# A change to a kernel

A Trainium2 kernel in raw Bass. Each change is traced through the code before it is run; then its result is given, and at the end why.

## The inputs

From the reference program:

~~~python
kernel_name = 'mk_cond_resid_d4_seqx_r8_055f47'
~~~

The reference program's inputs, by name, type and shape:

~~~text
x: float32 [8, 128, 512]
itok_B_2_6: int32 [8]
itok_B_1_7: int32 [8]
itok_B_0_23: int32 [8]
itok_Bx16_0_63: int32 [8, 16]
itok_B_207_1644: int32 [8]
L0_cond_W_gate: float32 [1376, 512]
L0_cond_W_up: float32 [1376, 512]
L0_cond_W_down: float32 [512, 1376]
L0_cond_A_gate: float32 [1, 16, 16, 512]
L0_cond_B_gate: float32 [1, 16, 1376, 16]
L0_cond_A_up: float32 [1, 16, 16, 512]
L0_cond_B_up: float32 [1, 16, 1376, 16]
L0_cond_A_down: float32 [1, 16, 16, 1376]
L0_cond_B_down: float32 [1, 16, 512, 16]
L1_cond_weight: float32 [512, 512]
L1_cond_bias: float32 [512]
L1_cond_lora_a_weights: float32 [8, 16, 512]
L1_cond_lora_b_weights: float32 [8, 512, 16]
L1_cond_scaling_factors: float32 [8]
L2_cond_W: float32 [512, 512]
L2_cond_b: float32 [512]
L2_cond_lora_As: float32 [32, 512, 16]
L2_cond_lora_Bs: float32 [32, 16, 512]
L3_cond_Wq: float32 [4096, 512]
L3_cond_Wk: float32 [1024, 512]
L3_cond_Wv: float32 [1024, 512]
L3_cond_Wo: float32 [512, 4096]
L3_cond_q_norm_w: float32 [128]
L3_cond_k_norm_w: float32 [128]
L3_cond_k_cache: float32 [64, 32, 8, 128]
L3_cond_v_cache: float32 [64, 32, 8, 128]
~~~

## The kernel

This version passes the check below. Parts that the changes do not touch are left out, as marked.

~~~python
from contextlib import ExitStack
import numpy as np
import concourse.bass as bass
from concourse import mybir
F32 = mybir.dt.float32
F32R = mybir.dt.float32r
I32 = mybir.dt.int32
ALU = mybir.AluOpType
ACT = mybir.ActivationFunctionType
AX = mybir.AxisListType
P = 128
B, S, H = 8, 128, 512
KT = H // P
# ... lines 14 to 20 left out
BLK = 4
NT = B * S
TB = BLK * S
D, HQ, HK = 128, 32, 8
# ... lines 25 to 28 left out
NK = L + S
# ... lines 30 to 42 left out
    def __init__(self, sem, base=0):
        self.sem, self.base, self.n = sem, base, 0
# ... lines 45 to 49 left out
def build_program(nc, a):
    x, out = a["x"], a["out"]
    x_scratch = nc.dram_tensor("x3_transposed", [B, P, 2 * KT * S], F32).ap()
    rope_scratch = nc.dram_tensor("rope_tables", [B, P, 4 * D], F32).ap()
    ctx = ExitStack()
    with ctx:
        def sem(name):
            return ctx.enter_context(nc.semaphore(name))
        def tensor(scope, name, shape, dt=F32):
            return scope.enter_context(nc.sbuf_tensor(name, shape, dt))
        bank = [ctx.enter_context(nc.psum_tensor(f"bank{i}", [P, 512], F32)) for i in range(2)]
        wide = [ctx.enter_context(nc.psum_tensor(f"wide{i}", [P, 1024], F32)) for i in range(2)]
        tail = [ctx.enter_context(nc.psum_tensor(f"tail{i}", [P, 512], F32)) for i in range(2)]
# ... lines 63 to 96 left out
        xT = tensor(w012, "xT", [P, KT, NT])
        xh = tensor(w012, "xh", [P, 2, KT, NT], F32R)
# ... lines 99 to 111 left out
        x_tok = tensor(w012, "x_tokens", [P, B, H])
# ... lines 113 to 128 left out
        w12_raw = flat(w_raw[:, :, :, :], "s w h").rearrange("p (t h) -> p t h", t=KT)
        w1T = flat(wT[:, :, :, :, :, :], "s w i k c").rearrange("p (i k o) -> p i k o", i=2, k=KT)
        w2T = flat(down_ring[:, :, :, :, :], "t s i n").rearrange("p (i k o) -> p i k o", i=2, k=KT)
        tg_hl, tu_hl = (flat(down_ring[:, t], "s i n").rearrange("p (i n) -> p i n", i=2) for t in range(2))
        early = arena[:, :]
        NB = FSUB * B * R
        ag_raw, au_raw = early[:, 0:H], early[:, H:2 * H]
        bgu_raw = [early[:, 2 * H + i * NB:2 * H + (i + 1) * NB].rearrange("p (b c) -> p b c", b=B) for i in range(2)]
        bgu_perm = [early[:, 2 * H + (2 + i) * NB:2 * H + (3 + i) * NB].rearrange("p (j c) -> p j c", j=FSUB) for i in range(2)]
        late = x_tok[:, :, :].rearrange("p b h -> p (b h)")
        NO = OSUB * B * R
        ad_raw, a1_raw = late[:, 0:F], late[:, F:F + H]
        bo_raw = [late[:, F + H + i * NO:F + H + (i + 1) * NO].rearrange("p (b c) -> p b c", b=B) for i in range(2)]
        bo_perm = [late[:, F + H + (2 + i) * NO:F + H + (3 + i) * NO].rearrange("p (j c) -> p j c", j=OSUB) for i in range(2)]
        w_raw3 = arena[:, 0:HP * H].rearrange("p (t h) -> p t h", t=HP)
        wkv_raw = arena[:, HP * H:(HP + 2 * G) * H].rearrange("p (t h) -> p t h", t=2 * G)
        pr_flat = arena[:, (HP + 2 * G) * H:(HP + 2 * G) * H + HP * NK]
        pr = pr_flat.rearrange("p (h k) -> p h k", h=HP)
        rope_all = pr_flat[:, 0:B * 4 * D].rearrange("p (b i j d) -> p b i j d", b=B, i=2, j=2)
        trig_in = silu[:, :, :].rearrange("p g (b d) -> p g b d", b=B)
        trig_out = flat(wd_raw[:, :, :, :], "s t c").rearrange("p (g b d) -> p g b d", g=2, b=B)
        s_in = sem("norm_weights_loaded")
        s_w = sem("pair_weights_loaded")
        s_trig = sem("angles_ready")
        s_sincos = sem("sines_ready")
        s_ropemade = sem("rope_tables_made")
# ... lines 155 to 161 stand in the diff
        s_ag, s_au, s_ad, s_a1 = (sem(f"{n}_rows_gathered") for n in ("ag", "au", "ad", "a1"))
        s_bgu = [sem(f"b_{n}_rows_gathered") for n in ("gate", "up")]
        s_bo = [sem(f"b_{n}_rows_gathered") for n in ("down", "1")]
        s_bias = sem("biases_loaded")
        s_perm = sem("b_gate_up_rows_in_order")
        s_permo = sem("b_rows_in_order")
        s_l2 = sem("layer2_adapters_gathered")
        s_xlo = sem("x_low_part_ready")
        s_tf = sem("lora_rows_full")
        s_mask = sem("lora_rows_masked")
        s_thi = sem("masked_rows_high_part_ready")
        s_tlo = sem("masked_rows_low_part_ready")
        s_ring = sem("b_columns_high_part_ready")
        s_ringlo = sem("b_columns_low_part_ready")
        s_hi = sem("weights_high_part_ready012")
        s_gu = sem("gate_up_full")
        s_si = sem("silu_ready")
        s_act = sem("act_ready")
        s_ah = sem("act_high_part_ready")
        s_al = sem("act_low_part_ready")
        s_d = sem("down_tile_used")
        s_grp = sem("layer_out_full")
        s_x1 = sem("x_updated")
        s_xh = sem("x_updated_high_part")
        s_xl = sem("x_updated_low_part")
        s_xs = sem("x_stored")
        m_full = [sem(f"bank_full{i}") for i in range(2)]
        m_free = [sem(f"bank_free{i}") for i in range(2)]
        NLOOP = (FT - 5) // 2
        class Uses:
# ... lines 192 to 195 left out
            def take(self, i):
                self.n[i] += 1
                return self.value(i)
        def in_steps(eng, uses, step, prepare, use, between=None, first=None):
# ... lines 200 to 204 left out
            with eng.Fori(0, NLOOP) as i:
                uses.loop = [i * n for n in step]
# ... lines 207 to 209 left out
            uses.loop = [0, 0, 0]
            uses.n = [n + (NLOOP - 1) * m for n, m in zip(uses.n, step)]
# ... lines 212 to 222 left out
        def half(c):
            return slice(c * TB, (c + 1) * TB)
# ... lines 225 to 229 left out
        early_jobs = [((s_ag, 16), [ag_raw[:, k * P:(k + 1) * P] for k in range(KT)], P, P, agT[:, :, :]),
                      ((s_au, 16), [au_raw[:, k * P:(k + 1) * P] for k in range(KT)], P, P, auT[:, :, :])]
# ... lines 232 to 237 left out
            late_jobs += spread((s_permo, i + 1), bo_perm[i], P, OSUB, t[:, :])
        def copy_jobs(eng, copy, which, uses, jobs):
            for i, (_, pieces, n, cols, dst) in enumerate(jobs):
                v = uses.take(i % 2)
                if i % 2 == which:
                    eng.wait_ge(m_full[which], v)
                    src = bank[which][0:n, 0:len(pieces) * P].rearrange("p (t c) -> p t c", c=P)
                    copy(dst, src[:, :, 0:cols]).then_inc(m_free[which], 1)
        def w12_dst(w, t):
            return w[:, :, :, t * P:(t + 1) * P]
        def gate_tile(name, j):
            return a[name][j * P:j * P + rows(j), :] if isinstance(j, int) else a[name][bass.ds(j * P, P), :]
        def down_tile(j):
            w = a["L0_cond_W_down"]
            return (w[:, j * P:j * P + rows(j)] if isinstance(j, int) else w[:, bass.ds(j * P, P)]).rearrange("(t p) f -> p t f", p=P)
        def load_gate_up(eng, j, buf):
            n = rows(j)
            for w, name in enumerate(("L0_cond_W_gate", "L0_cond_W_up")):
                eng.dma_start(w_raw[0:n, buf, w, :], gate_tile(name, j)).then_inc(s_wr[buf], 16)
        def back_uses(i):
            n = i % 2
            jobs = early_jobs, gate_up_jobs, late_jobs
            return (2 * KT // 2 + sum(len(j[n::2]) for j in jobs) + FT + 2 * len(range(n, FT, 2)) + 2 * (KT // 2) + i // 2 + 1)
        def load_down(eng, j, buf):
            eng.dma_start(wd_raw[:, buf, :, 0:rows(j)], down_tile(j)).then_inc(s_wdr[buf], 16)
        with nc.Block() as block:
# ... lines 264 to 271 stand in the diff
                    load_down(sp, j, j)
                sp.dma_start(normw[:, 0, :], a["L3_cond_q_norm_w"].rearrange("(o d) -> o d", o=1).to_broadcast([P, D])).then_inc(s_in, 16)
                sp.dma_start(normw[:, 1, :], a["L3_cond_k_norm_w"].rearrange("(o d) -> o d", o=1).to_broadcast([P, D])).then_inc(s_in, 16)
                sp.dma_start(freq[:, :], a["inv_freq"].rearrange("(o d) -> o d", o=1).to_broadcast([P, D // 2])).then_inc(s_in, 16)
                sp.wait_ge(s_ropemade, 1)
                sp.dma_start(rope_scratch.rearrange("b p n -> p b n"), rope_all.rearrange("p b i j d -> p b (i j d)")).then_inc(s_ropest, 16)
                for c in range(2):
                    sp.wait_ge(s_xl, 2 * 2 * KT + (c + 1) * KT)
                    for i in range(c * BLK, (c + 1) * BLK):
                        sp.dma_start(x_scratch[i].rearrange("p (t c) -> p t c", t=2 * KT),
                                     xh[:, :, :, i * S:(i + 1) * S].rearrange("p i k c -> p (i k) c").bitcast(F32)).then_inc(s_xs, 16)
                    for i in range(c * BLK, (c + 1) * BLK):
                        sp.wait_ge(m_free[i % 2], back_uses(i))
                        sp.dma_start(out[i], x_tok[:, i, :]).then_inc(s_init, 16)
                sp.wait_ge(s_ropest, 16)
            @block.gpsimd
            def _(pool):
                nc.gpsimd.memset(ident[:, :], 0.0).then_inc(s_const, 1)
                nc.gpsimd.memset(hot16[:, :], 1.0).then_inc(s_const, 1)
                nc.gpsimd.memset(hot32[:, :], 1.0).then_inc(s_const, 1)
                nc.gpsimd.iota(lane[:, :], [[0, 1]], base=0, channel_multiplier=1).then_inc(s_const, 1)
                pool.wait_ge(s_const, 4)
                nc.gpsimd.affine_select(ident[:, :], ident[:, :], [[-1, P]], ALU.not_equal, 1.0, base=0,
                                        channel_multiplier=1).then_inc(s_const, 1)
                nc.gpsimd.affine_select(hot16[:, :], hot16[:, :], [[-R, B]], ALU.is_ge, 0.0, base=0,
                                        channel_multiplier=1).then_inc(s_const, 1)
                nc.gpsimd.affine_select(hot32[:, :], hot32[:, :], [[-PSIZE, P // PSIZE]], ALU.is_ge, 0.0, base=0,
                                        channel_multiplier=1).then_inc(s_const, 1)
                pool.wait_ge(s_const, 7)
                nc.gpsimd.affine_select(hot16[:, :], hot16[:, :], [[R, B]], ALU.is_ge, 0.0, base=R - 1,
                                        channel_multiplier=-1).then_inc(s_const, 1)
                nc.gpsimd.affine_select(hot32[:, :], hot32[:, :], [[PSIZE, P // PSIZE]], ALU.is_ge, 0.0, base=PSIZE - 1,
                                        channel_multiplier=-1).then_inc(s_const, 1)
                def gather(dst, index, src, done):
                    nc.gpsimd.indirect_dma_start(
                        dst, None, src, bass.IndirectOffsetOnAxis(ap=index, axis=0)).then_inc(done, 16)
                pool.wait_ge(s_rows, 1)
                gather(ag_raw, row_r[:, 0:1], a["L0_cond_A_gate"].rearrange("l a r h -> (l a r) h"), s_ag)
                gather(au_raw, row_r[:, 0:1], a["L0_cond_A_up"].rearrange("l a r h -> (l a r) h"), s_au)
                for i, name in enumerate(("L0_cond_B_gate", "L0_cond_B_up")):
                    for b in range(B):
                        gather(bgu_raw[i][0:FPART, b, :], row_f[0:FPART, b:b + 1],
                               a[name].rearrange("l a (p j) r -> (l a p) (j r)", j=FSUB), s_bgu[i])
                for i in range(2):
                    pool.wait_ge(m_full[i], KT)
                gather(ad_raw, row_r[:, 0:1], a["L0_cond_A_down"].rearrange("l a r h -> (l a r) h"), s_ad)
                gather(a1_raw, row_r[:, 1:2], a["L1_cond_lora_a_weights"].rearrange("a r h -> (a r) h"), s_a1)
                gather(scale1[:, :], own_slot[:, :], a["L1_cond_scaling_factors"].rearrange("(a o) -> a o", o=1), s_scale)
                for i, (index, src) in enumerate(((row_d, a["L0_cond_B_down"].rearrange("l a (p j) r -> (l a p) (j r)", j=OSUB)),
                                                  (row_o, a["L1_cond_lora_b_weights"].rearrange("a (p j) r -> (a p) (j r)", j=OSUB)))):
                    for b in range(B):
                        gather(bo_raw[i][:, b, :], index[:, b:b + 1], src, s_bo[i])
                for i in range(2):
                    pool.wait_ge(s_bo[i], 16 * B)
                    nc.gpsimd.tensor_copy(bo_perm[i].rearrange("p j (b r) -> p b j r", r=R),
                                          bo_raw[i].rearrange("p b (j r) -> p b j r", r=R)).then_inc(s_permo, 1)
                gather(b2T[:, :], row_r[:, 2:3], a["L2_cond_lora_Bs"].rearrange("a r o -> (a r) o"), s_l2)
                for b in range(B):
                    for k in range(KT):
                        gather(a2T[:, k, b, :], row_i[:, b, k:k + 1], a["L2_cond_lora_As"].rearrange("a i r -> (a i) r"), s_l2)
                pool.wait_ge(s_d, 2 * FT)
                load_projections(nc, a, 0, w_raw3, wkv_raw, s_w)
            @block.tensor
            def _(pe):
                uses = Uses()
                def begin(i):
                    v = uses.value(i)
                    if not (isinstance(v, int) and v == 0):
                        pe.wait_ge(m_free[i], v)
                def fill(i, pieces, n, cols):
                    begin(i)
                    for c, piece in enumerate(pieces):
                        m = piece.shape[0]
                        last = nc.tensor.transpose(bank[i][0:n, c * P:c * P + cols], piece, ident[0:m, 0:m])
                    uses.take(i)
                    last.then_inc(m_full[i], 1)
                def jobs_of(jobs):
                    for i, (wait, pieces, n, cols, _) in enumerate(jobs):
                        pe.wait_ge(*wait)
                        fill(i % 2, pieces, n, cols)
                def lora_rows(aT, c, t, masked):
                    if masked:
                        pe.wait_ge(s_mask, masked)
                    for k in range(KT):
                        last = nc.tensor.matmul(tail[t][:, :], aT(k), xT[:, k, half(c)], start=(k == 0), stop=(k == KT - 1))
                    last.then_inc(s_tf, 1)
                def both_parts(out, w, rhs, start, stop=False):
                    for w_part, r_part in ((0, 0), (0, 1), (1, 0)):
                        last = nc.tensor.matmul(out, w(w_part), rhs(r_part), start=(start and w_part + r_part == 0),
# ... lines 361 to 378 stand in the diff
                    for w in range(2):
                        fill(w, [w_raw[0:n, buf, w, k * P:(k + 1) * P] for k in range(KT)], P, n)
                def gate_use(j, buf):
                    n = rows(j)
                    if isinstance(j, int) and j == FT - 1:
                        begin(0)
                        begin(1)
                    pe.wait_ge(s_ringlo, j + 1)
                    for c in range(2):
                        if not isinstance(j, int) or j:
                            pe.wait_ge(s_act, j * 2 + (c - 1))
                        for w, t in enumerate((tg_hl, tu_hl)):
                            out = wide[c][0:n, w * TB:(w + 1) * TB]
                            for k in range(KT):
                                both_parts(out, lambda i: wT[:, buf, w, i, k, 0:n], lambda i: xh[:, i, k, half(c)], k == 0)
                            if isinstance(j, int) and j == 0:
                                pe.wait_ge(s_tlo, 2 * c + w + 1)
                            last = both_parts(out, lambda i: b_ring[:, buf, w, i, 0:n], lambda i: t[:, i, half(c)], False, True)
                        last.then_inc(s_gu, 1)
                in_steps(pe, uses, GATE_STEP, gate_prepare, gate_use, lambda: jobs_of(late_jobs))
                def w12_jobs(i, tiles):
                    pe.wait_ge(s_w12[i], 16)
                    for t in tiles:
                        fill(t % 2, [w12_raw[:, t, k * P:(k + 1) * P] for k in range(KT)], P, P)
                for c in range(2):
                    def down_prepare(j, buf):
                        n = rows(j)
                        pe.wait_ge(s_wdr[buf], (j - buf) * 8 + (c * (FT // 2 + 1 - buf) + 1) * 16)
                        fill(buf, [wd_raw[:, buf, t, 0:n] for t in range(KT)], n, P)
                    def down_use(j, buf):
# ... lines 409 to 415 left out
                        pe.wait_ge(m_free[buf], uses.value(buf))
# ... lines 417 to 423 left out
                    in_steps(pe, uses, DOWN_STEP, down_prepare, down_use)
# ... lines 425 to 430 left out
                    for h in range(KT):
                        nc.tensor.matmul(quarter(h), bdT[:, h * P:(h + 1) * P], tg[:, half(c)], start=False, stop=True).then_inc(s_grp, 1)
                    w12_jobs(c, (0, 1) if c else (2, 3))
                def to_tokens(c):
                    pe.wait_ge(s_x1, 2 * 2 * KT + (c + 1) * KT)
                    for i in range(c * BLK, (c + 1) * BLK):
                        fill(i % 2, [xT[:, k, i * S:(i + 1) * S] for k in range(KT)], P, P)
                for n, (aT, w, bT, t) in enumerate(((lambda k: a1T[:, k, :], w1T, b1T, tu),
                                                    (lambda k: a2T[:, k].rearrange("p b r -> p (b r)"), w2T, b2T, tg))):
                    if n:
                        pe.wait_ge(s_l2, 16 * (1 + B * KT))
                        begin(0)
                        begin(1)
                    for c in range(2):
# ... lines 445 to 447 left out
                            lora_rows(aT, c, c, 5 + 2 * n + c)
                        pe.wait_ge(s_xl, done)
                        for h in range(KT):
                            pe.wait_ge(s_x1, done + h + 1)
                            for k in range(KT):
                                both_parts(quarter(h), lambda i: w[:, i, k, h * P:(h + 1) * P], lambda i: xh[:, i, k, half(c)], k == 0)
                            if h == 0:
                                pe.wait_ge(s_mask, 7 + 2 * n + c)
                            nc.tensor.matmul(quarter(h), bT[:, h * P:(h + 1) * P], t[:, half(c)], start=False, stop=True).then_inc(s_grp, 1)
                            if n == c == 0 and h == 0:
                                w12_jobs(1, (2, 3))
                            if n == c == 1 and h == 1:
                                to_tokens(0)
                to_tokens(1)
            @block.scalar
            def _(act_e):
                ac = nc.scalar
                uses = Uses()
                for i, n in enumerate(("itok_B_2_6", "itok_B_1_7", "itok_B_0_23")):
                    act_e.dma_start(adapters[:, i, :], a[n].rearrange("(o b) -> o b", o=1).to_broadcast([P, B])).then_inc(s_small, 16)
                act_e.dma_start(seqlens[:, :], a["itok_B_207_1644"].rearrange("(o b) -> o b", o=1).to_broadcast([P, B])).then_inc(s_small, 16)
                act_e.dma_start(table[:, :, :, :].rearrange("p b t g -> p (b t g)"),
                                a["itok_Bx16_0_63"].rearrange("(o b) n -> o (b n)", o=1).to_broadcast([P, B * NPP])).then_inc(s_small, 16)
                act_e.dma_start(bias1[:, :], a["L1_cond_bias"].rearrange("(t p) -> p t", p=P), allow_slow_non_contiguous=True).then_inc(s_bias, 16)
                act_e.dma_start(bias2[:, :], a["L2_cond_b"].rearrange("(t p) -> p t", p=P), allow_slow_non_contiguous=True).then_inc(s_bias, 16)
                def high(i, dst, src):
# ... lines 474 to 485 stand in the diff
                for i in range(3):
                    high_row(i)
                copy_jobs(act_e, ac.copy, 0, uses, gate_up_jobs)
                high_row(3)
                for i in range(2):
                    act_e.wait_ge(m_free[i], uses.value(i))
                def gate_prepare(j, buf):
                    n = rows(j)
                    for w in range(2):
                        high(w, wT[:, buf, w, 0, :, 0:n], bank[w][:, :].rearrange("p (k c) -> p k c", k=KT)[:, :, 0:n])
                    if not isinstance(j, int) or j + 2 < FT:
                        load_gate_up(act_e, j + 2, buf)
                    for w, t in enumerate((bgT, buT)):
                        cols = t[:, j * P:j * P + n] if isinstance(j, int) else t[:, bass.ds(j * P, P)]
                        last = ac.copy(b_ring[:, buf, w, 0, 0:n], cols)
                    last.then_inc(s_ring, 1)
                def gate_use(j, buf):
                    n = rows(j)
                    for c in range(2):
                        act_e.wait_ge(s_gu, j * 2 + (c + 1))
                        ac.activation(silu[0:n, c, :], wide[c][0:n, 0:TB], ACT.Silu).then_inc(s_si, 1)
                in_steps(act_e, uses, GATE_STEP, gate_prepare, gate_use, lambda: copy_jobs(act_e, ac.copy, 0, uses, late_jobs))
                act_e.dma_start(w12_raw, a["L1_cond_weight"].rearrange("(t p) h -> p t h", p=P)).then_inc(s_w12[0], 16)
                act_e.wait_ge(m_free[1], uses.value(1))
                def w12_jobs(w):
                    for t in range(KT):
                        high(t % 2, w12_dst(w, t)[:, 0], bank[t % 2][:, :].rearrange("p (k c) -> p k c", k=KT))
                def updated(n, c):
                    act_e.wait_ge(s_grp, 2 * KT * n + KT * c + KT)
                    for h in range(KT):
                        act_e.wait_ge(s_x1, 2 * KT * n + KT * c + h + 1)
                        ac.copy(xh[:, 0, h, half(c)], xT[:, h, half(c)]).then_inc(s_xh, 1)
                for c in range(2):
                    def down_prepare(j, buf):
                        n = rows(j)
                        if not isinstance(j, int) or j >= 2:
                            act_e.wait_ge(s_d, j + (c * FT - 1))
                        elif c:
                            act_e.wait_ge(s_d, FT)
                        else:
                            act_e.wait_ge(s_act, 2 * j + 1)
                        ac.copy(ad_ring[0:n, buf, 0, :], tile(adT, j)[0:n, :])
                        ac.copy(act_hl[0:n, buf, 0, :], tile(act, j)[0:n, half(c)]).then_inc(s_ah, 1)
                        high(buf, wdT[0:n, buf, 0, :], bank[buf][0:n, :])
                        if not isinstance(j, int) or j + 2 < FT:
                            load_down(act_e, j + 2, buf)
                        elif c == 0:
                            load_down(act_e, buf, buf)
                    in_steps(act_e, uses, DOWN_STEP, down_prepare, lambda j, buf: None,
                             first=(lambda: updated(0, 0)) if c else (lambda: act_e.wait_ge(s_act, 2 * FT)))
                    if c == 0:
                        w12_jobs(w1T)
                        act_e.dma_start(w12_raw, a["L2_cond_W"].rearrange("(t p) h -> p t h", p=P)).then_inc(s_w12[1], 16)
                w12_jobs(w2T)
                updated(0, 1)
                act_e.wait_ge(s_trig, 1)
                for i in range(2):
                    last = ac.activation(trig_out[:, i, :, :], trig_in[:, i, :, :], ACT.Sin)
                last.then_inc(s_sincos, 1)
                for n in (1, 2):
                    for c in range(2):
                        updated(n, c)
                        for i in range(c * BLK, (c + 1) * BLK) if n == 2 else ():
                            v = uses.take(i % 2)
                            if i % 2 == 0:
                                act_e.wait_ge(m_full[0], v)
                                ac.copy(x_tok[:, i, :], bank[0][:, :]).then_inc(m_free[0], 1)
            @block.vector
            def _(dve):
                step = Count(s_dve)
                uses = Uses()
# ... lines 557 to 559 left out
                v = nc.vector
                dve.wait_ge(s_const, 9)
                dve.wait_ge(s_small, 16 * 5)
                v.tensor_copy(lane_f[:, :], lane[:, :])
                v.tensor_scalar(lane16[:, :], lane[:, :], R - 1, None, ALU.bitwise_and)
                v.tensor_scalar(lane32[:, :], lane[:, :], PSIZE - 1, None, ALU.bitwise_and)
                for i in range(3):
                    last = v.tensor_tensor(own[:, i, :], adapters[:, i, :], hot16[:, :], ALU.mult)
                then(last)
                then(v.tensor_reduce(own1[:, 0:3], own[:, :, :], AX.X, ALU.add))
                v.tensor_copy(own_slot[:, :], own1[:, 1:2])
                for i in range(3):
                    v.scalar_tensor_tensor(row_r[:, i:i + 1], own1[:, i:i + 1], float(R), lane16[:, :], ALU.mult, ALU.add)
                v.tensor_scalar(row_f[:, :], adapters[:, 0, :], float(FPART), lane_f[:, 0:1], ALU.mult, ALU.add)
                v.tensor_scalar(row_d[:, :], adapters[:, 0, :], float(P), lane_f[:, 0:1], ALU.mult, ALU.add)
                v.tensor_scalar(row_o[:, :], adapters[:, 1, :], float(P), lane_f[:, 0:1], ALU.mult, ALU.add)
                for k in range(KT):
                    v.tensor_scalar(row_i[:, :, k], adapters[:, 2, :], float(H), float(k * P), ALU.mult, ALU.add)
                for g in range(P // PSIZE):
                    last = v.tensor_scalar(picked[:, :, g], table[:, :, :, g].rearrange("p b t -> p (b t)"),
                                           hot32[:, g:g + 1], None, ALU.mult)
                then(last)
                then(v.tensor_reduce(kv_f[:, :], picked[:, :, :], AX.X, ALU.add))
                v.tensor_scalar(kv_f[:, :], kv_f[:, :], float(PSIZE), None, ALU.mult)
                then(v.tensor_copy(own1[:, 3:4], lane32[:, :]))
                v.tensor_scalar(row_kv[:, :], kv_f[:, :], own1[:, 3:4], float(NPAIR), ALU.add, ALU.mult)
# ... lines 586 to 595 stand in the diff
                    v.tensor_copy(bgu_perm[i][0:FPART].rearrange("p j (b r) -> p b j r", r=R),
                                  bgu_raw[i][0:FPART].rearrange("p b (j r) -> p b j r", r=R)).then_inc(s_perm, 1)
                masks = Count(s_tf)
                def mask_rows(dst, t, c, mask):
                    masks.n += 1
                    dve.wait_ge(s_tf, masks.value())
                    v.tensor_tensor(dst[:, half(c)].rearrange("p (b c) -> p b c", b=BLK), tail[t][:, :].rearrange("p (b c) -> p b c", b=BLK),
                                    mask[:, c * BLK:(c + 1) * BLK].rearrange("p (b o) -> p b o", o=1).to_broadcast([P, BLK, S]),
                                    ALU.mult).then_inc(s_mask, 1)
                order(0)
# ... lines 606 to 611 stand in the diff
                    uses.take(i)
                    dve.wait_ge(s_hi, uses.take(2))
                    v.tensor_tensor(dst, src, hi, ALU.subtract).then_inc(m_free[i], 1)
                def gate_prepare(j, buf):
                    n = rows(j)
                    for w in range(2):
                        low(w, wT[:, buf, w, 1, :, 0:n], bank[w][:, :].rearrange("p (k c) -> p k c", k=KT)[:, :, 0:n], wT[:, buf, w, 0, :, 0:n])
                    dve.wait_ge(s_ring, j + 1)
                    for w, t in enumerate((bgT, buT)):
                        cols = t[:, j * P:j * P + n] if isinstance(j, int) else t[:, bass.ds(j * P, P)]
                        last = v.tensor_tensor(b_ring[:, buf, w, 1, 0:n], cols, b_ring[:, buf, w, 0, 0:n], ALU.subtract)
                    last.then_inc(s_ringlo, 1)
                def gate_use(j, buf):
                    n = rows(j)
                    for c in range(2):
                        dve.wait_ge(s_si, j * 2 + (c + 1))
                        v.tensor_tensor(tile(act, j)[0:n, half(c)], silu[0:n, c, :], wide[c][0:n, TB:2 * TB], ALU.mult).then_inc(s_act, 1)
                def low_rows():
                    for i in range(4):
                        dve.wait_ge(s_thi, i + 1)
                        v.tensor_tensor((tg_hl, tu_hl)[i % 2][:, 1, half(i // 2)], (tg, tu)[i % 2][:, half(i // 2)],
                                        (tg_hl, tu_hl)[i % 2][:, 0, half(i // 2)], ALU.subtract).then_inc(s_tlo, 1)
                in_steps(dve, uses, GATE_STEP, gate_prepare, gate_use, lambda: copy_jobs(dve, v.tensor_copy, 1, uses, late_jobs), low_rows)
                dve.wait_ge(s_scale, 16)
                then(v.tensor_scalar(mask1[:, :], hot16[:, :], scale1[:, 0:1], None, ALU.mult))
                def w12_jobs(w, tiles):
                    for t in tiles:
                        low(t % 2, w12_dst(w, t)[:, 1], bank[t % 2][:, :].rearrange("p (k c) -> p k c", k=KT), w12_dst(w, t)[:, 0])
                def update(n, c, bias):
                    for h in range(KT):
                        dve.wait_ge(s_grp, 2 * KT * n + KT * c + h + 1)
                        if bias is None:
                            ins = v.tensor_tensor(xT[:, h, half(c)], quarter(h), xT[:, h, half(c)], ALU.add)
                        else:
                            ins = v.scalar_tensor_tensor(xT[:, h, half(c)], quarter(h), bias[:, h:h + 1], xT[:, h, half(c)], ALU.add, ALU.add)
                        ins.then_inc(s_x1, 1)
                def low_x(n, c):
                    for h in range(KT):
                        dve.wait_ge(s_xh, 2 * KT * n + KT * c + h + 1)
                        v.tensor_tensor(xh[:, 1, h, half(c)], xT[:, h, half(c)], xh[:, 0, h, half(c)], ALU.subtract).then_inc(s_xl, 1)
                for c in range(2):
                    def down_prepare(j, buf):
                        n = rows(j)
                        dve.wait_ge(s_ah, j + (c * FT + 1))
                        v.tensor_tensor(ad_ring[0:n, buf, 1, :], tile(adT, j)[0:n, :], ad_ring[0:n, buf, 0, :], ALU.subtract)
                        v.tensor_tensor(act_hl[0:n, buf, 1, :], tile(act, j)[0:n, half(c)], act_hl[0:n, buf, 0, :], ALU.subtract).then_inc(s_al, 1)
                        low(buf, wdT[0:n, buf, 1, :], bank[buf][0:n, :], wdT[0:n, buf, 0, :])
                    in_steps(dve, uses, DOWN_STEP, down_prepare, lambda j, buf: None,
# ... lines 660 to 679 left out
                for i, shift in ((0, 0.0), (1, 0.25)):
                    red = trig_in[:, i, :, :]
                    then(v.tensor_scalar(turned, angle, 1.0 / TWO_PI, shift, ALU.mult, ALU.add))
                    then(v.tensor_scalar(turned, turned, ROUND, ROUND, ALU.add, ALU.subtract))
# ... lines 684 to 710 left out
                def to_tokens(c):
                    for i in range(c * BLK, (c + 1) * BLK):
                        n = uses.take(i % 2)
                        if i % 2 == 1:
                            dve.wait_ge(m_full[1], n)
                            v.tensor_copy(x_tok[:, i, :], bank[1][:, :]).then_inc(m_free[1], 1)
# ... lines 717 to 720 left out
        build_attention(nc, a, ctx, tensor, sem, bank, wide, tail, ident, seq_f, row_kv, prime, w_raw3, wkv_raw, pr, s_w, s_ropest, s_xs, s_init, x_scratch, rope_scratch, out)
# ... lines 722 to 727 left out
def build_attention(nc, a, ctx, tensor, sem, bank, wide, tail, ident, seq_f, row_kv, prime, w_raw3, wkv_raw, pr, s_w, s_ropest, s_xs, s_init, x_scratch, rope_scratch, out):
# ... lines 729 to 732 left out
    prT = tensor(ctx, "prT", [P, 2, JT, REP * S], F32R)
    wkvT = tensor(ctx, "wkvT", [P, 2, KT, 2 * G * D], F32R)
    xTb = tensor(ctx, "xTb", [P, 2, KT, S], F32R)
# ... lines 736 to 739 left out
    oT = tensor(ctx, "oT", [P, 2, G, REP * S], F32R)
# ... lines 741 to 744 left out
    qT = tensor(ctx, "qT", [P, G, REP * S], F32R)
# ... lines 746 to 838 left out
    def head(h):
        i = h if h < REP else h + G
        return slice(i, i + 1)
# ... lines 842 to 845 left out
    with nc.Block() as block:
        @block.gpsimd
        def _(pool):
# ... lines 849 to 884 left out
            def split_values(pair, b, n, then_x, shared=True):
# ... lines 886 to 902 left out
                nc.gpsimd.tensor_tensor(vt[:, 1, :, :], v_raw[:, :, :], vt[:, 0, :, :], ALU.subtract).then_inc(s_vs, 1)
# ... lines 904 to 945 left out
        def _(pe):
            def turn(pair, b, before, front, back, extra, projected, ahead):
                n, u = unit(pair, b), unit(pair, b - 1)
                full = [Count(c, before[i]) for i, c in enumerate(c_full)]
                def begin(i):
                    pe.wait_ge(c_free[i], full[i].value() + FIRST)
# ... lines 952 to 956 left out
                def project(i, w, first=0, count=NPROD):
                    if first == 0:
                        begin(i)
                    for step in range(first, first + count):
                        k, (x_part, w_part) = step // 3, PASSES[step % 3]
                        last = nc.tensor.matmul(bank[i][:, :], xTb[:, x_part, k, :], w[:, w_part, k, :],
# ... lines 963 to 981 left out
                def transposes(i, pieces):
                    begin(i)
                    for c, piece in enumerate(pieces):
                        last = nc.tensor.transpose(bank[i][:, c * P:(c + 1) * P], piece, ident[:, :])
# ... lines 986 to 1005 left out
                def values_new(g):
                    if g == 0:
                        pe.wait_ge(j_free, u + 1)
                    else:
                        begin(0)
                    sums(g, JT - 1).then_inc(s_pv, 1)
                def score(h):
# ... lines 1013 to 1018 left out
                    for c in range(2):
                        out = wide[h % 2][:, c * H:c * H + NK // 2]
                        for q_part, k_part in PASSES:
                            last = nc.tensor.matmul(out, (qT, qT_low)[q_part][:, g, i * S:(i + 1) * S],
# ... lines 1023 to 1064 left out
                def output(h0, m):
                    for h in range(h0, h0 + m):
                        if h % REP == 0:
                            pe.wait_ge(s_o, u * G + h // REP + 1 + FIRST)
                        for o_part, w_part in ((0, 0), (0, 1), (1, 0)):
                            last = nc.tensor.matmul(tail[0][:, :], oT[:, o_part, h // REP, (h % REP) * S:(h % REP + 1) * S], woT[:, w_part, h, :],
# ... lines 1071 to 1083 left out
                if front:
# ... lines 1085 to 1087 left out
                    begin(0)
# ... lines 1089 to 1110 left out
        def _(act):
            ac = nc.scalar
            def high_weights(i, count, dst, done):
                act.wait_ge(w_full[i], count)
                ac.copy(dst[:, 0], w_place[i].rearrange("p (t c) -> p t c", t=KT)).then_inc(done, 1)
            def turn(pair, b, before, front, back, extra, projected, ahead):
# ... lines 1117 to 1121 left out
                def squares(i, h0, m):
                    for h in range(m):
                        head = bank[i][:, h * D:(h + 1) * D]
                        last = ac.activation(head, head, ACT.Square, accum_out=ss[:, h0 + h:h0 + h + 1])
                    last.then_inc(c_free[i], 1)
                def high(bank_no, nth, dst, src):
                    act.wait_ge(c_full[bank_no], before[bank_no] + nth)
                    ac.copy(dst, src).then_inc(s_high, 1)
                def high_probs(g, w):
                    act.wait_ge(t_full[w], u * G + g + 1)
                    ac.copy(prT[:, 0, 2 * w:2 * w + 2, :], wide[w][:, :].rearrange("p (j c) -> p j c", j=2)).then_inc(s_phi, 1)
                def copy_values(g):
                    act.wait_ge(s_pv, u * G + g + 1 + FIRST)
                    ac.copy(oT[:, 0, g, :], tail[g][:, :]).then_inc(s_ohi, 1)
                def exponential(h):
                    act.wait_ge(s_nm, n * HP + h + 1)
                    ac.activation(pr[:, h, :], pr[:, h, :], ACT.Exp, bias=nm[:, h:h + 1], scale=q_scale[:, 0, head(h)],
                                  accum_out=den[:, h:h + 1]).then_inc(s_exp, 1)
                def normalise(of, h):
# ... lines 1141 to 1144 left out
                    ac.activation(pr[:, h, :], pr[:, h, :], ACT.Copy, scale=rden[:, h:h + 1]).then_inc(s_p[h // SOON], 1)
                def new_keys_values(n):
                    arrive()
                    act.wait_ge(s_vs, n + FIRST)
                    ac.copy(v_raw[:, LT, :], bank[0][:, G * D:2 * G * D]).then_inc(s_vnew, 1)
                    act.wait_ge(s_rope, n * G + FIRST)
                    ac.copy(qk[:, REP:REP + G, :], bank[0][:, 0:G * D].rearrange("p (h d) -> p h d", d=D)).then_inc(s_kc, 1)
# ... lines 1152 to 1157 left out
                if back:
# ... lines 1159 to 1161 left out
                    ac.copy(prT[:, 0, JT - 1, :], tail[1][:, :]).then_inc(s_phi, 1)
                    for h in range(SOON, HP):
                        normalise(u, h)
                if front:
# ... lines 1166 to 1168 left out
                    ac.copy(qk[:, REP + G:NH, :], bank[0][:, :].rearrange("p (h d) -> p h d", d=D)).then_inc(s_q1, 1)
                    act.wait_ge(s_q1, n + 1)
                    squares(0, REP + G, REP)
                if back:
# ... lines 1173 to 1175 left out
                    ac.copy(prT[:, 0, JT - 1, :], bank[0][:, :]).then_inc(s_phi, 1)
                    copy_values(0)
                own = BACK[0] if back else 0
                if front:
                    high(1, 2, kT[:, 0, 0:L], bank[1][:, :])
                if back:
                    copy_values(1)
                if front:
                    high(0, 3 + own, kT[:, 1, 0:L], bank[0][:, :])
                    high(1, 3, qT[:, 0, :], bank[1][:, :])
                    high(0, 4 + own, kT[:, :, L:NK], bank[0][:, 0:G * S].rearrange("p (g c) -> p g c", g=G))
                    high(1, 4, qT[:, 1, :], bank[1][:, :])
                if back:
                    act.wait_ge(*((s_keyno, n + 3) if front else (s_added, 1)))
                    act.wait_ge(s_y, u + 1)
                    ac.copy(y[:, :], tail[0][:, :]).then_inc(s_yadd, 1)
# ... lines 1192 to 1206 left out
        def _(dve):
            v = nc.vector
            half = D // 2
            def low_weights(ready, count, i, dst):
                dve.wait_ge(ready, count)
                v.tensor_tensor(dst[:, 1], w_place[i].rearrange("p (t c) -> p t c", t=KT), dst[:, 0],
                                ALU.subtract).then_inc(w_free[i], 1)
            def turn(pair, b, before, front, back, extra, projected, ahead):
# ... lines 1215 to 1234 left out
                def rotate(h0, m0, kinds):
                    for k0, m, kind in kinds:
# ... lines 1237 to 1239 left out
                        v.tensor_tensor(s[:, :, 0:half], q[:, :, half:D], sin_w[:, :, 0:half].to_broadcast([P, m, half]), ALU.mult)
                        last = v.tensor_tensor(s[:, :, half:D], q[:, :, 0:half], sin_w[:, :, half:D].to_broadcast([P, m, half]), ALU.mult)
                    then(last)
                    return v.tensor_tensor(ra[:, h0:h0 + m0, :], ra[:, h0:h0 + m0, :], rb[:, 0:m0, :], ALU.add)
                def low_probs(g, w):
                    dve.wait_ge(s_phi, u * 6 + 3 * g + w + 1)
                    v.tensor_tensor(prT[:, 1, 2 * w:2 * w + 2, :], wide[w][:, :].rearrange("p (j c) -> p j c", j=2),
                                    prT[:, 0, 2 * w:2 * w + 2, :], ALU.subtract).then_inc(t_free[w], 1)
                def low_new(g):
                    dve.wait_ge(s_phi, u * 6 + 3 * g + 3)
                    src, done = (bank[0], c_free[0]) if g else (tail[1], j_free)
                    v.tensor_tensor(prT[:, 1, JT - 1, :], src[:, :], prT[:, 0, JT - 1, :], ALU.subtract).then_inc(done, 1)
                def halves(t):
                    return t.rearrange("p (c k) -> p c k", c=2)
                def low(nth, i, dst, src, high_part):
                    dve.wait_ge(s_high, n * 5 + nth)
                    v.tensor_tensor(dst, src, high_part, ALU.subtract).then_inc(c_free[i], 1)
# ... lines 1257 to 1278 left out
                def low_values(g):
                    dve.wait_ge(s_ohi, u * G + g + 1)
                    v.tensor_tensor(oT[:, 1, g, :], tail[g][:, :], oT[:, 0, g, :], ALU.subtract).then_inc(s_o, 1)
                if front:
                    arrive()
                    v.tensor_copy(qk[:, 0:REP, :], bank[1][:, :].rearrange("p (h d) -> p h d", d=D)).then_inc(s_q0, 1)
# ... lines 1285 to 1306 left out
                if front:
                    low(1, 1, kT_low[:, 0, 0:L], bank[1][:, :], kT[:, 0, 0:L])
                    low(2, 0, kT_low[:, 1, 0:L], bank[0][:, :], kT[:, 1, 0:L])
                    rotate(REP + G, REP, ((REP + G, REP, 0),)).then_inc(s_rope, 1)
                    low(3, 1, qT_low[:, 0, :], bank[1][:, :], qT[:, 0, :])
                    low(4, 0, kT_low[:, :, L:NK], bank[0][:, 0:G * S].rearrange("p (g c) -> p g c", g=G), kT[:, :, L:NK])
                    low(5, 1, qT_low[:, 1, :], bank[1][:, :], qT[:, 1, :])
# ... lines 1314 to 1344 left out
def kernel(**inputs):
# ... lines 1346 to 1351 left out
    args["out"] = nc.dram_tensor("out", [B, S, H], F32, kind="ExternalOutput").ap()
# ... lines 1353 to 1355 left out
~~~

## The check

Each version is built for the chip and then run in the instruction-level simulator with its race detector on. The run must end, and the outputs must be finite and agree with the reference within bounds. A version can fail by a data race, a semaphore race, a deadlock, NaN or inf, wrong values, a read of memory that it has not written, or a refusal by the build. The simulator fills memory that was never written with NaN and refuses most reads of bytes that still belong to an earlier tile.

## Change 1, to the kernel above

~~~diff
--- before.py
+++ after.py
@@ -155,7 +155,7 @@
         s_ropest = sem("rope_tables_stored")
         s_back = sem("x_tokens_ready")
         s_init = sem("out_started")
-        s_x = [sem(f"x_half{i}_loaded") for i in range(2)]
+        s_x = [sem(f"x_sequence{i}_loaded") for i in range(B)]
         s_wr = [sem(f"gate_up_tile_loaded{i}") for i in range(2)]
         s_wdr = [sem(f"down_tile_loaded{i}") for i in range(2)]
         s_w12 = [sem(f"w{i}_loaded") for i in (1, 2)]
@@ -264,8 +264,8 @@
             @block.sync
             def _(sp):
                 sp.wait_ge(s_small, 16 * 5)
-                for c in range(2):
-                    sp.dma_start(x_tok[:, c * BLK:(c + 1) * BLK, :], x[c * BLK:(c + 1) * BLK].rearrange("b p h -> p b h")).then_inc(s_x[c], 16)
+                for i in range(B):
+                    sp.dma_start(x_tok[:, i, :], x[i]).then_inc(s_x[i], 16)
                 for j in range(2):
                     load_gate_up(sp, j, j)
                 for j in range(2):
@@ -361,18 +361,21 @@
                                                 stop=(stop and w_part == 1))
                     return last
                 pe.wait_ge(s_const, 5)
+                def x_fill(i):
+                    pe.wait_ge(s_x[i], 16)
+                    fill(i % 2, [x_tok[:, i, k * P:(k + 1) * P] for k in range(KT)], P, P)
+                for i in range(BLK):
+                    x_fill(i)
+                jobs_of(early_jobs)
                 for c in range(2):
-                    pe.wait_ge(s_x[c], 16)
-                    for k in range(KT):
-                        fill(k % 2, [x_tok[:, c * BLK + i, k * P:(k + 1) * P] for i in range(BLK)], P, P)
-                jobs_of(early_jobs)
-                begin(0)
-                begin(1)
-                for c in range(2):
+                    begin(0)
+                    begin(1)
                     for i, w in enumerate((agT, auT)):
                         lora_rows(lambda k: w[:, k, :], c, i, 2 * c + i - 1 if c else 0)
+                        for j in range(2) if c == 0 else ():
+                            x_fill(BLK + 2 * i + j)
                 jobs_of(gate_up_jobs)
-                pe.wait_ge(s_xlo, 2 * KT)
+                pe.wait_ge(s_xlo, B)
                 def gate_prepare(j, buf):
                     n = rows(j)
                     pe.wait_ge(s_wr[buf], (j - buf) * 16 + 32)
@@ -474,12 +477,15 @@
                     act_e.wait_ge(m_full[i], uses.take(i))
                     uses.take(2)
                     ac.copy(dst, src).then_inc(s_hi, 1)
-                for c in range(2):
-                    for k in range(KT):
-                        act_e.wait_ge(m_full[k % 2], uses.take(k % 2))
-                        ac.copy(xT[:, k, half(c)], bank[k % 2][:, :])
-                        ac.copy(xh[:, 0, k, half(c)], bank[k % 2][:, :]).then_inc(m_free[k % 2], 1)
+                def x_copies(sequences):
+                    for i in sequences:
+                        act_e.wait_ge(m_full[i % 2], uses.take(i % 2))
+                        src = bank[i % 2][:, :].rearrange("p (k c) -> p k c", k=KT)
+                        ac.copy(xT[:, :, i * S:(i + 1) * S], src)
+                        ac.copy(xh[:, 0, :, i * S:(i + 1) * S], src).then_inc(m_free[i % 2], 1)
+                x_copies(range(BLK))
                 copy_jobs(act_e, ac.copy, 0, uses, early_jobs)
+                x_copies(range(BLK, B))
                 def high_row(i):
                     act_e.wait_ge(s_mask, i + 1)
                     ac.copy((tg_hl, tu_hl)[i % 2][:, 0, half(i // 2)], (tg, tu)[i % 2][:, half(i // 2)]).then_inc(s_thi, 1)
@@ -586,10 +592,12 @@
                 then(v.tensor_scalar(row_i[:, :, :], row_i[:, :, :], lane_f[:, 0:1], None, ALU.add))
                 v.tensor_scalar(mask0[:, :], hot16[:, :], SCALE0, None, ALU.mult)
                 v.tensor_scalar(mask2[:, :], hot16[:, :], SCALE2, None, ALU.mult).then_inc(s_rows, 1)
-                for c in range(2):
-                    for k in range(KT):
-                        dve.wait_ge(m_free[k % 2], uses.take(k % 2))
-                        v.tensor_tensor(xh[:, 1, k, half(c)], xT[:, k, half(c)], xh[:, 0, k, half(c)], ALU.subtract).then_inc(s_xlo, 1)
+                def x_low(sequences):
+                    for i in sequences:
+                        cols = slice(i * S, (i + 1) * S)
+                        dve.wait_ge(m_free[i % 2], uses.take(i % 2))
+                        v.tensor_tensor(xh[:, 1, :, cols], xT[:, :, cols], xh[:, 0, :, cols], ALU.subtract).then_inc(s_xlo, 1)
+                x_low(range(BLK))
                 copy_jobs(dve, v.tensor_copy, 1, uses, early_jobs)
                 def order(i):
                     dve.wait_ge(s_bgu[i], 16 * B)
@@ -606,6 +614,8 @@
                 for c in range(2):
                     for i, t in enumerate((tg, tu)):
                         mask_rows(t, i, c, mask0)
+                        if c == 0:
+                            x_low(range(BLK + 2 * i, BLK + 2 * i + 2))
                 order(1)
                 copy_jobs(dve, v.tensor_copy, 1, uses, gate_up_jobs)
                 def low(i, dst, src, hi):
~~~

### Trace

1. The diff, hunk by hunk:
 - `s_x` grows from 2 to `B` = 8 semaphores.
 - SP: two half loads of `x_tok` become eight, one per sequence, each on its own `s_x[i]`.
 - PE: x fills go per sequence on bank `i % 2`. Fills 0-3 come first, then `early_jobs`. Fills 4-7 sit between the c = 0 `lora_rows` calls, and `begin(0)`/`begin(1)` now run for each c. The `s_xlo` wait is `B`.
 - ACT: `x_copies` over 0-3, early copies, `x_copies` over 4-7. It writes `xT` and `xh[:, 0]`.
 - DVE: `x_low` over 0-3, early copies.
 - DVE: `x_low` over 4,5 and 6,7 after the two c = 0 `mask_rows`.

2. Loads. `x_tok[:, i, :]` and `x[i]` are both [128, 512]. Each load adds 16 to its own semaphore, and `x_fill(i)` waits for 16. The Trainium skill (DMA page) says that only the full 16 means all data landed, and that in-flight transfers want a semaphore each. This holds. Six more semaphores are set against the 256 on the core, of which some are reserved; the printed lines do not give the total, and growth is small.

3. Bank counts on PE. Bank 0 fills: x0, x2, early job 0, x4, x6, giving `m_full[0]` = 1, 2, 3, 4, 5. Bank 1: x1, x3, early job 1, x5, x7, also 1 to 5. The old order was four x fills per bank and then one early job, also 5. So later values, and the `2 * KT // 2` term plus the early job in `back_uses`, stay right.

4. Could `m_free[1]` be met by the wrong increment? Its increments are ACT x1, ACT x3, DVE early job 1, ACT x5, ACT x7. PE's fill of early job 1 waits for 2 in `begin`, and DVE copies only after `m_full[1]` reaches 3. The fill of x5 waits for `m_free[1]` 3, so ACT's fourth increment follows DVE's third. The chain is strict; `m_free[0]` comes from ACT alone here.

5. ACT and DVE in the x phase. For i = 4, ACT waits `m_full[0]` >= 4 and copies bank 0 as [128, 4, 128] into `xT[:, :, 512:640]`, then into `xh[:, 0]`, incrementing on the second. DVE waits `m_free[0]` >= 4 and subtracts the same columns. For i = 7, both values are 5 on bank 1. The operands have matching shapes and legal memories: ACT reads PSUM, DVE reads two SBUF inputs at the same start partition.

6. Do `lora_rows` read written columns? For c = 0, `begin` waits 3 on both banks: x0-x3 and `agT`/`auT` are stored. For c = 1, it waits 5 on both: x4-x7 are stored. `s_xlo` reaches 8 = `B` after all lows, the same number as `2 * KT`.

7. Deadlock? PE lora 0 (c = 0) needs no mask and x4, x5 need ACT only. DVE mask 1 waits on `s_tf`, then `x_low` 4,5 waits on ACT. Lora 1 needs no mask; x6, x7 need `m_free` 4, which is ACT's x4, x5. Lora c = 1 waits `s_mask` 1 then 2, which DVE provides after x_low 4,5. ACT takes x4-x7 before `high_row(0)`, whose `s_mask` wait is 1. No cycle appears.

8. Who else waits on `m_full`? The pool queue, unchanged:
 `for i in range(2): pool.wait_ge(m_full[i], KT)`
 With `KT` = 4 this stands before the writes to `late`, which is the flat view of `x_tok`. In the old order, 4 on each bank was exactly the eight x fills. In the new order, 4 means bank 0 has had x0, x2, early, x4 and bank 1 x1, x3, early, x5. The fills of x6 and x7 are not covered.

9. Do the pool's writes touch x6 or x7? `x_tok[:, 6, :]` is columns 3072-3583 and `x_tok[:, 7, :]` 3584-4095. `hot16` spreads 128 partitions over 8 sequences, so R = 16; H = 512 with `(p j)` over 128 gives OSUB = 4, so NO = 4 * 8 * 16 = 512. Then `ad_raw` is 0 to F, `a1_raw` F to F+512, `bo_raw` F+512 to F+1536, `bo_perm` F+1536 to F+2560. The view is 4096 wide, so F <= 1536. The two `bo_raw` therefore end at or below 3072: the gathers reach x0-x5 only, whose fills the wait covers.

10. The `bo_perm` copies remain. `NLOOP = (FT - 5) // 2` must give at least one trip, since `uses.n` adds `(NLOOP - 1) * m`; FT is then at least 7 and F exceeds 768. `bo_perm[1]` ends at F+2560, above 3328, so it overlaps x6. For an F near 1400, `bo_perm` covers about 2936 to 3960 and overlaps both.

11. Does anything else order those copies after PE's reads? `nc.gpsimd.tensor_copy(bo_perm[i]...` waits `s_bo[i]` >= 128, which counts only the pool's own gathers. Those gathers follow `m_full` 4 on both banks, met once the x5 fill ends. PE then runs lora 1 (16-row adapters, four matmuls), waits `m_free[0]` 4 and reads `x_tok[:, 6, ...]` and x7. No pool wait depends on `m_full` 5, `m_free` 5, `s_xlo` or `s_mask`. The Trainium skill's overview says engines are parallel and synchronise only through semaphores, so this write after read is unordered. In time the sixteen gathers probably leave PE far ahead, so the values would likely be right, but that gap is not an order.

12. Weighing: counts, banks and masks close. One fault stands: the stale `pool.wait_ge(m_full[i], KT)` lets the `bo_perm` writes go unordered against the transposes of x6 and x7. An ordering-based race detector should report a data race on `x_tok`, ahead of any value error. The residual doubt is a detector that goes by actual timing.

Verdict before the run: it fails with a data race (chance of passing: 10 in 100).

### Result

The version failed with a data race.

~~~text
RaceCondition: Single-core race (core 0)
WRITE(x_tokens) without proper synchronization with prior op READ(x_tokens) which is PE instruction #41, but this WRITE is only synchronized with PE instructions through #36.
Prior Instruction I-396 :  PE Matmult wait:S[bank_free0]>=4 out=[dt.float32@bank0_set:[[512, 128], [1, 128]]] in=[dt.float32@ident_set:[[128, 128], [1, 128]], dt.float32@x_tokens_set+3072:[[4096, 128], [1, 128]]] start_tensor_calc=True stop_tensor_calc=True is_transpose=True tile_size=(128, 128) tile_position=(0, 0) 
Current Instruction I-229 :  PL TensorCopy wait:S[b_down_rows_gathered]>=128 out=[dt.float32@x_tokens_set+2912:[[4096, 128], [16, 8], [128, 4], [1, 16]]] in=[dt.float32@x_tokens_set+1888:[[4096, 128], [1, 512]]]  update:S[b_rows_in_order]++1
~~~

## Trying a fix

Steps 8 to 11 found this. The WRITE I-229 is the `bo_perm[0]` copy, starting at `x_tokens` column 2912; the READ I-396, PE #41, transposes sequence 6 from column 3072 after `bank_free0` 4. The pool's order on PE ends at #36. Its `m_full` wait needs five fills per bank.

~~~diff
--- before.py
+++ after.py
@@ -314,5 +314,5 @@
                                a[name].rearrange("l a (p j) r -> (l a p) (j r)", j=FSUB), s_bgu[i])
                 for i in range(2):
-                    pool.wait_ge(m_full[i], KT)
+                    pool.wait_ge(m_full[i], KT + 1)
                 gather(ad_raw, row_r[:, 0:1], a["L0_cond_A_down"].rearrange("l a r h -> (l a r) h"), s_ad)
                 gather(a1_raw, row_r[:, 1:2], a["L1_cond_lora_a_weights"].rearrange("a r h -> (a r) h"), s_a1)
~~~

The fifth `m_full` increment of each bank is the fill of x6 or x7, so every transpose of `x_tok` precedes the late gathers and copies. Of the pool's work, those fills need only what it issues before this wait, so no cycle arises. PE adds later counts in order, so the wait stays sound. The remaining risk is a second fault that the first one hid; the traced counts and masks show none. Chance of passing: 93 in 100.

The patched version passed the check.

The pass confirms that five fills per bank order the copies after the transposes of x6 and x7; the patched version was not run on a chip. It cures the fault and keeps the whole change. The late gathers now also wait for those two fills, though `ad_raw`, `a1_raw` and `bo_raw` reach only x0 to x5. Keeping the wait for `KT` before the gathers and putting the wait for `KT + 1` before the `bo_perm` copies would hold back, of the pool's writes to `x_tok`, only those that reach x6 and x7; that form was not run.

## Why change 1 failed

The rule is that a counted wait orders what follows it only after the work that its number stands for, and after whatever that work is itself ordered behind. `pool.wait_ge(m_full[i], KT)` was exact while each bank took four x fills before its early job; the reordering put the early job among the four.

The Trainium skill's overview says that engines synchronise only through semaphores, so a chip has no order here either, and an early copy would corrupt x6. Whether the gathers' time hides it on a chip was not tried.

The trace in hindsight. The forecast was right, by the real cause. Steps 8 to 11 decided it: the stale count of 4, the `x_tok` view and the missing order.

Step 7 is false in "x4, x5 need ACT only": x5's `begin` waits `m_free[1]` 3, and the third increment is DVE's copy of early job 1, as step 4 itself says. That value is already met at `begin(1)`, so no cycle follows. The same step says that DVE provides `s_mask` 1 and 2 after `x_low` 4,5; that holds for 2 only, since 1 comes from the first `mask_rows`, before that `x_low`. This too adds no cycle. Step 1 places fills 4-7 between the c = 0 `lora_rows` calls; only x4 and x5 lie between them, and x6 and x7 follow the second call, as step 11 has it. Step 11's "No pool wait depends on" those counts holds only for the waits before the copies: the later `pool.wait_ge(s_d, 2 * FT)` does come after x6 and x7, but it stands behind the copies and cannot order them.

Steps 9 and 10 rested on left-out lines for F, R and `FT` and bounded them; the copy's source at 1888 = F + 512 fixes F = 1376. `bo_perm[0]` alone, 2912 to 3423, reaches x6 already, and `bo_perm[1]`, 3424 to 3935, reaches x6 and x7. The result settles step 12's doubt about a detector that goes by timing.

To carry over. When a change reorders the increments of a counted semaphore, recount for every unchanged wait on it which work its number now stands for. Then check which bytes the accesses behind that wait touch.
